# A change to a kernel

A Trainium2 kernel in raw Bass. Each change is traced through the code before it is run; then its result is given, and at the end why.

## The inputs

From the reference program:

~~~python
kernel_name = 'mk_perceiver_d4_seqx_r8_05fcd3'
~~~

The reference program's inputs, by name, type and shape:

~~~text
x: float32 [16, 64, 128]
ctx_1024: float32 [16, 1601, 128]
mask_BxS2_bk1: bool [16, 1601]
L0_xattn_Wq: float32 [128, 512]
L0_xattn_Wkv: float32 [128, 1024]
L0_xattn_Wo: float32 [512, 128]
L0_xattn_ln_x_g: float32 [128]
L0_xattn_ln_x_b: float32 [128]
L0_xattn_ln_l_g: float32 [128]
L0_xattn_ln_l_b: float32 [128]
L0_xattn_ln_o_g: float32 [128]
L0_xattn_ln_o_b: float32 [128]
L0_attn_Wq: float32 [64, 128]
L0_attn_Wk: float32 [64, 128]
L0_attn_Wv: float32 [128, 128]
L0_attn_Wog: float32 [128, 128]
L0_attn_Wi: float32 [8, 128]
L0_attn_bi: float32 [8]
L0_attn_Wf: float32 [8, 128]
L0_attn_bf: float32 [8]
L0_attn_ln_w: float32 [128]
L0_attn_ln_b: float32 [128]
L0_attn_Wout: float32 [128, 128]
L0_ffn_Wg: float32 [128, 8]
L0_ffn_W1: float32 [8, 128, 256]
L0_ffn_b1: float32 [8, 256]
L0_ffn_W2: float32 [8, 256, 128]
L0_ffn_b2: float32 [8, 128]
L1_xattn_W_q: float32 [128, 1024]
L1_xattn_W_k: float32 [128, 1024]
L1_xattn_W_v: float32 [128, 1024]
L1_xattn_W_o: float32 [1024, 128]
L1_xattn_b_o: float32 [128]
L1_attn_Wq: float32 [128, 128]
L1_attn_Wk: float32 [128, 128]
L1_attn_fc1_w: float32 [16, 1]
L1_attn_fc1_b: float32 [16]
L1_attn_fc2_w: float32 [128, 16]
L1_attn_fc2_b: float32 [128]
L1_ffn_w12: float32 [8, 512, 128]
L1_ffn_w3: float32 [8, 128, 256]
L1_ffn_gate_w: float32 [8, 128]
L2_xattn_Wq: float32 [128, 128]
L2_xattn_bq: float32 [128]
L2_xattn_Wk: float32 [128, 128]
L2_xattn_bk: float32 [128]
L2_xattn_Wv: float32 [128, 128]
L2_xattn_bv: float32 [128]
L2_attn_ln1_g: float32 [128]
L2_attn_ln1_b: float32 [128]
L2_attn_qkv_w: float32 [384, 128]
L2_attn_proj_w: float32 [128, 128]
L2_attn_proj_b: float32 [128]
L2_attn_pre_w: float32 [16, 16]
L2_attn_pre_b: float32 [16]
L2_attn_post_w: float32 [16, 16]
L2_attn_post_b: float32 [16]
L2_attn_ln2_g: float32 [128]
L2_attn_ln2_b: float32 [128]
L2_attn_fc1_w: float32 [512, 128]
L2_attn_fc1_b: float32 [512]
L2_attn_lnh_g: float32 [512]
L2_attn_lnh_b: float32 [512]
L2_attn_fc2_w: float32 [128, 512]
L2_attn_fc2_b: float32 [128]
L2_attn_gamma1: float32 [128]
L2_attn_gamma2: float32 [128]
L2_ffn_Wg: float32 [128, 8]
L2_ffn_bg: float32 [8]
L2_ffn_W1: float32 [8, 128, 512]
L2_ffn_b1: float32 [8, 512]
L2_ffn_W2: float32 [8, 512, 128]
L2_ffn_b2: float32 [8, 128]
L3_xattn_gamma_x: float32 [128]
L3_xattn_beta_x: float32 [128]
L3_xattn_gamma_l: float32 [128]
L3_xattn_beta_l: float32 [128]
L3_xattn_Wq: float32 [128, 512]
L3_xattn_Wkv: float32 [128, 1024]
L3_xattn_Wo: float32 [512, 128]
L3_attn_Wq_down: float32 [128, 1024]
L3_attn_Wk_down: float32 [128, 1024]
L3_attn_Wv_down: float32 [128, 1024]
L3_attn_Wq_up_c: float32 [64, 4]
L3_attn_Wq_up_e: float32 [64, 4]
L3_attn_Wk_up_c: float32 [64, 4]
L3_attn_Wk_up_e: float32 [64, 4]
L3_attn_Wv_up: float32 [64, 8]
L3_attn_Wc: float32 [128, 128]
L3_ffn_wf: float32 [128, 128]
L3_ffn_uf: float32 [128, 128]
L3_ffn_bf: float32 [128]
L3_ffn_wi: float32 [128, 128]
L3_ffn_ui: float32 [128, 128]
L3_ffn_bi: float32 [128]
L3_ffn_wc: float32 [128, 128]
L3_ffn_uc: float32 [128, 128]
L3_ffn_bc: float32 [128]
L3_ffn_wo: float32 [128, 128]
L3_ffn_uo: float32 [128, 128]
L3_ffn_bo: float32 [128]
L3_ffn_in_c: float32 [128]
~~~

## The kernel

This version passes the check below. Parts that the changes do not touch are left out, as marked.

~~~python
from contextlib import ExitStack
import numpy as np
import concourse.bass as bass
from concourse import mybir
ALU = mybir.AluOpType
ACT = mybir.ActivationFunctionType
AX = mybir.AxisListType.X
F32 = mybir.dt.float32
F32R = mybir.dt.float32r
BF16 = mybir.dt.bfloat16
U8 = mybir.dt.uint8
P = 128
D = 128
BATCHES = 16
SEQ = 64
TILES = BATCHES * SEQ // P
TOKENS = BATCHES * SEQ
CTX = 1601
BANK = 512
# ... lines 20 to 24 left out
    def sb(self, name, shape, dtype=F32):
        return self.ctx.enter_context(self.nc.sbuf_tensor(f"{self.name}_{name}", shape, dtype))
# ... lines 27 to 63 left out
        self.at, self.n, self.turn = 0, 0, 0
    def go_to(self, at, turn):
        self.at, self.n, self.turn = at, 0, turn
# ... lines 67 to 77 left out
def cross_attention_stage(core, name, w, heads, scale, normed=False, masked=False, rotary=False, out_norm=False):
    nc, lat = core.nc, core.lat
    NH, HD = heads, 64
    R = NH // 2
    GROUPS = R // 2
    GCOLS = 2 * P
    CT = -(-CTX // P)
    TAIL = CTX - (CT - 1) * P
    KEYS = CTX + (SEQ if normed else 0)
    tile_of_keys = [(k * P, min(P, CTX - k * P)) for k in range(CT)] + ([(CTX, SEQ)] if normed else [])
    KT = len(tile_of_keys)
    CHUNKS = [(c * BANK, min(BANK, KEYS - c * BANK)) for c in range(-(-KEYS // BANK))]
    CTX_CHUNKS = [(c * BANK, min(BANK, CTX - c * BANK)) for c in range(-(-CTX // BANK))]
    COLS = KEYS if rotary else KEYS + KEYS % 2
    SCORE_CHUNKS = [(c0, min(BANK, COLS - c0)) for c0, _ in CHUNKS]
    HALVES = [(0, 2 * BANK), (2 * BANK, KEYS - 2 * BANK)]
# ... lines 94 to 103 stand in the diff
        wv_rows, wo_rows = early_only.sb("wv_rows", [P, NH * HD]), early_only.sb("wo_rows", [P, R, D])
        wvT = early_only.sb("wvT", [P, R, D])
# ... lines 106 to 119 stand in the diff
        prob = s.sb("prob", [P, 2, KEYS])
        if rotary:
            queries = s.sb("queries", [P, 2, R * P])
        else:
            queries = s.sb("queries", [P, R * P])
            keys_hi, keys_lo = s.sb("keys_hi", [P, 2, COLS], F32R), s.sb("keys_lo", [P, 2, COLS], F32R)
            queries_hi, queries_lo = s.sb("queries_hi", [P, 2, R * P], F32R), s.sb("queries_lo", [P, 2, R * P], F32R)
# ... lines 127 to 129 left out
        outT = s.sb("outT", [P, TOKENS])
        if normed:
# ... lines 132 to 170 left out
        if normed:
# ... lines 172 to 175 left out
        if split_sums:
            rows_hi_ready, rows_ready = s.sem("rows_hi_ready"), s.sem("rows_ready")
            probs_hi, probs_lo = s.sem("probs_hi"), s.sem("probs_lo")
        if rotary:
            unturned_ready, crossed_ready, keys_turned = s.sem("unturned_ready"), s.sem("crossed_ready"), s.sem("keys_turned")
        else:
            hi_ready, keys_split, queries_split = s.sem("hi_ready"), s.sem("keys_split"), s.sem("queries_split")
        score_half, peak_ready, exp_done, prob_ready = (s.sem("score_half"), s.sem("peak_ready"), s.sem("exp_done"),
                                                        s.sem("prob_ready"))
        sums_done, sums_kept = s.sem("sums_done"), s.sem("sums_kept")
        act_full, act_free, dve_full, dve_free = s.sem("act_full"), s.sem("act_free"), s.sem("dve_full"), s.sem("dve_free")
# ... lines 187 to 194 stand in the diff
            if first:
                lane["A"].go_to(ACT_FIRST, ACT_FIRST)
                lane["D"].go_to(DVE_FIRST, 0)
            else:
                lane["A"].go_to(ACT_FIRST - ACT_MISSING + ACT_BATCH * b, ACT_FIRST - ACT_MISSING + ACT_BATCH * parity)
                lane["D"].go_to(DVE_FIRST - DVE_MISSING + DVE_BATCH * b, 0)
        def go_to_end(lane):
            for jobs, ln, first, missing, each in ((2 + QJOBS + ACT_PROJ, lane["A"], ACT_FIRST, ACT_MISSING, ACT_BATCH),
                                                   (2, lane["D"], DVE_FIRST, DVE_MISSING, DVE_BATCH)):
                at = first - missing + each * BATCHES - jobs
                ln.go_to(at, at)
# ... lines 206 to 210 left out
        def preceding(pair, parity, t):
            return (pair, parity, t - 1) if t else (pair - (1 - parity), 1 - parity, R - 1)
        def tile_number(pair, parity, t):
# ... lines 214 to 219 stand in the diff
                sp.dma_start(dst, src).then_inc(done, 16)
                loads[done] += 1
            def move_context(pair, parity, tiles, done, store=False):
                whole = (core.ctx_hat if (rotary or store) else core.w["ctx_1024"])[bass.ds(pair * 2 + parity, 1)]
# ... lines 224 to 230 left out
            def load_own(pair, parity):
                if normed:
# ... lines 233 to 272 left out
            if rotary:
                with nc.allow_non_contiguous_dma("head halves"):
                    for dst, src in ((wq, w["Wq"]), (wk, wk_src)):
                        for half in range(2):
                            for h in range(2):
                                at = half * SEQ + h * SEQ // 2
# ... lines 279 to 322 left out
        def _(pe):
# ... lines 324 to 333 left out
            def fold_weights(left, right, before):
                pe.wait_ge(w_kept, before)
                for f in range(QUADS_OF):
                    if f >= 2:
                        pe.wait_ge(w_kept, before + f - 1)
                    for odd in range(2):
                        part = slice(odd * SEQ, (odd + 1) * SEQ)
# ... lines 341 to 345 left out
            def fill(name):
                ln = lane[name]
                count = ln.count() - len(ln.banks) + 1
                if not isinstance(count, int) or count > 0:
                    pe.wait_ge(ln.free, count)
                return ln.bank()
            def filled(name, ins):
                ins.then_inc(lane[name].full, 1)
                lane[name].next()
            def turn_context(pair, parity, chunks):
# ... lines 356 to 360 left out
                for c in chunks:
                    c0, n = CTX_CHUNKS[c]
                    bank = fill("AD"[c % 2])
                    for k in range(c0 // P, -(-(c0 + n) // P)):
                        size = tile_of_keys[k][1]
# ... lines 366 to 369 left out
            def make_queries(pair, parity):
                own = yT[:, bass.ds((pair * 2 + parity) * SEQ, SEQ)]
# ... lines 372 to 377 left out
            def project(pair, parity, t):
                for c0, n in CHUNKS:
                    filled("A", nc.tensor.matmul(fill("A")[:, 0:n], wk[:, t, :], keysT[:, c0:c0 + n], start=True, stop=True))
            def scores(pair, parity, t, first=False):
                tile = tile_number(pair, parity, t)
                if not first:
                    pe.wait_ge(peak_ready if masked else exp_done, tile)
                own = slice(t * P, (t + 1) * P)
                if not rotary and t == 0:
                    pe.wait_ge(keys_split, pair * 2 + parity + 1)
                    pe.wait_ge(queries_split, pair * 2 + parity + 1)
                for c, (c0, n) in enumerate(SCORE_CHUNKS):
                    cols = slice(c0, c0 + n)
                    if rotary:
                        if c % 2 == 0:
                            pe.wait_ge(keys_turned, 2 * tile + c // 2 + 1)
                        mm = nc.tensor.matmul(score[:, cols], queries[:, parity, own], projected[:, t % 2, cols],
                                              start=True, stop=True)
                    else:
                        nc.tensor.matmul(score[:, cols], queries_hi[:, parity, own], keys_hi[:, parity, cols], start=True, stop=False)
                        nc.tensor.matmul(score[:, cols], queries_hi[:, parity, own], keys_lo[:, parity, cols], start=False, stop=False)
                        mm = nc.tensor.matmul(score[:, cols], queries_lo[:, parity, own], keys_hi[:, parity, cols],
                                              start=False, stop=True)
                    if c in (1, len(CHUNKS) - 1):
                        mm.then_inc(score_half, 1)
            def turn_probs(pair, parity, t, quads):
# ... lines 404 to 414 stand in the diff
                    for name, count in turned.items():
# ... lines 416 to 427 stand in the diff
                    if split_sums:
                        nc.tensor.matmul(sums[:, 0:GCOLS], rows_hi[0:n, parity, k, :], probs, start=(k == 0), stop=False)
                        nc.tensor.matmul(sums[:, 0:GCOLS], rows_lo[0:n, parity, k, :], probs, start=False, stop=False)
                        mm = nc.tensor.matmul(sums[:, 0:GCOLS], rows_hi[0:n, parity, k, :], probT_lo[0:n, group % 2, k, :],
                                              start=False, stop=(k == KT - 1))
                    else:
                        mm = nc.tensor.matmul(sums[:, 0:GCOLS], rows[0:n, parity, k, :], probs,
                                              start=(k == 0), stop=(k == KT - 1))
                if part == 1:
                    mm.then_inc(sums_done, 1)
            def output(pair, parity):
                pe.wait_ge(sums_kept, GROUPS * (pair * 2 + parity + 1))
                bank = fill("A")
# ... lines 441 to 443 left out
                filled("A", mm)
            def emptied(counts):
                for name in "AD":
                    pe.wait_ge(lane[name].free, counts[name])
            def prepared(last=False):
                return {name: lane[name].count() for name in "AD"}
            def batch(pair, parity, first=False, last=False):
                go_to_batch(lane, pair * 2 + parity, parity, first)
                before, after = preceding(pair, parity, 0)[0:2], following(pair, parity, R - 1)[0:2]
                turned = prepared()
                for t in range(R):
                    if rotary and t < R - 1:
                        project(*following(pair, parity, t))
                    scores(pair, parity, t, first and t == 0)
                    if rotary and t == R - 1 and not last:
                        emptied(keys_kept)
                        project(*after, 0)
                    if not (first and t == 0):
                        turn_probs(*preceding(pair, parity, t), (0, 1, 2))
                    prepares = t == CTX_SLOT and not last
                    if prepares:
                        turn_context(*after, (0, 2))
                    back, group, part = sums_of_slot(t)
                    if not (first and back):
# ... lines 468 to 474 stand in the diff
                        turn_probs(*preceding(pair, parity, t), (3,))
                    if t % 2 == 0:
                        turned = prepared()
# ... lines 478 to 480 left out
            if early:
                turn_context(0, 0, (0, 2, 1))
                turn_context(0, 0, (3,))
                emptied(prepared())
            pe.wait_ge(w_loaded, LOADS)
            if not rotary:
                turn_weights((wq_rows, wk_rows), 0)
            turn_tiles_pe(nc, pe, core.ident[:], y[:], lane_bank[0:2], y_ready, 1, y_turned)
            if not rotary:
# ... lines 490 to 497 left out
            emptied(prepared())
# ... lines 499 to 525 left out
        def _(act):
# ... lines 527 to 537 left out
            def keep_weights(turned, before):
                for j in range(len(turned) * QUADS_OF):
                    quad = j % QUADS_OF
                    act.wait_ge(w_turned, before + j + 1)
                    nc.scalar.copy(turned[j // QUADS_OF][:, 4 * quad:4 * quad + 4, :].rearrange("p i d -> p (i d)"),
                                   score[:, (j % 4) * BANK:(j % 4 + 1) * BANK]).then_inc(w_kept, 1)
# ... lines 544 to 551 left out
            def take():
                act.wait_ge(lane["A"].full, lane["A"].count() + 1)
                return lane["A"].bank()
            def emptied(ins):
                ins.then_inc(lane["A"].free, 1)
                lane["A"].next()
            def keep_own(pair, parity):
                if normed:
                    nc.scalar.copy(keysT[:, CTX:KEYS], yT[:, bass.ds((pair * 2 + parity) * SEQ, SEQ)])
            def keep_context():
                for c in range(0, len(CTX_CHUNKS), 2):
                    c0, n = CTX_CHUNKS[c]
                    bank = take()
                    emptied(nc.scalar.copy(keysT[:, c0:c0 + n], bank[:, 0:n]))
            def keep_queries(parity):
                for job in range(QJOBS):
                    bank = take()
                    if not rotary:
                        emptied(nc.scalar.copy(queries[:, job * BANK:(job + 1) * BANK], bank[:]))
                        continue
                    for q in range(4):
                        part = slice(32 * q, 32 * q + 32)
# ... lines 574 to 583 stand in the diff
                    act.wait_ge(rows_loaded[parity], 32 * (pair + 1))
                    nc.scalar.copy(rows_hi[:, parity], rows[:, parity]).then_inc(rows_hi_ready, 1)
                    return
                act.wait_ge(gained_ready, pair * 2 + parity + 1)
                nc.scalar.copy(rows[:, parity, 0:CT, :], gained[:]).then_inc(rows_ready, 1)
            def keep_projected(t):
                for c, (c0, n) in enumerate(CHUNKS):
                    bank = take()
                    emptied(nc.scalar.copy(unturned[:, t % 2, c0:c0 + n], bank[:, 0:n]))
                    if c in (1, len(CHUNKS) - 1):
                        act.drain().then_inc(unturned_ready, 1)
            def exps(pair, parity, t):
                act.wait_ge(peak_ready, tile_number(pair, parity, t) + 1)
# ... lines 597 to 609 stand in the diff
                                              bank[0:size, (k0 % 4) * P:(k0 % 4 + n) * P].rearrange("p (i r) -> p i r", r=P))
# ... lines 611 to 620 stand in the diff
            def keep_output(pair, parity):
                bank = take()
                dst = outT[:, bass.ds((pair * 2 + parity) * SEQ, SEQ)]
                if "b_o" in w:
                    emptied(nc.scalar.activation(dst, bank[:, 0:SEQ], ACT.Identity, bias=out_bias[:]))
                else:
                    emptied(nc.scalar.copy(dst, bank[:, 0:SEQ]))
            def batch(pair, parity, first=False, last=False, no_stats=False):
                go_to_batch(lane, pair * 2 + parity, parity, first)
                before, after = preceding(pair, parity, 0)[0:2], following(pair, parity, R - 1)[0:2]
                for t in range(R):
                    if t:
# ... lines 633 to 653 stand in the diff
                        keep_output(*before)
            if early:
                keep_context()
            if not rotary:
                keep_weights((wqT, wkT), 0)
            keep_turned_act(nc, act, yT, lane_bank[0:2], y_turned, 1, yT_kept)
            if not rotary:
# ... lines 661 to 663 left out
            if not early:
                keep_context()
            keep_queries(0)
# ... lines 667 to 673 stand in the diff
            if normed or split_sums:
                keep_rows(0, 0)
            if masked:
# ... lines 677 to 679 left out
            with act.Fori(1, LAST) as pair:
                batch(pair, 0)
                batch(pair, 1)
# ... lines 683 to 691 stand in the diff
            if out_norm:
                normalize_act(nc, act, core.eps(EPS_5), TILES, stats, var_ready, std_ready, 3)
        @block.gpsimd
        def _(pool):
            if normed:
# ... lines 697 to 703 left out
            if rotary:
                nc.gpsimd.memset(queries[:], 0.0)
            pool.drain()
            nc.gpsimd.memset(neg_peak[:], 0.0).then_inc(cleared, 1)
            if normed:
                pool.wait_ge(gains_loaded, GAINS)
            pool.wait_ge(w_loaded, LOADS)
            def make_xhat(b):
                pool.wait_ge(crstd_ready, b + 1)
                pool.wait_ge(xhat_stored, 32 * b)
                nc.gpsimd.tensor_tensor(xhat[:], raw[:], over_last(mean_var[:, :, 0], D), ALU.subtract).then_inc(raw_used, 1)
# ... lines 715 to 724 left out
            def turn_keys(pair, parity, t):
                tile = tile_number(pair, parity, t)
                for h, (c0, n) in enumerate(HALVES):
# ... lines 728 to 731 left out
                for h, (c0, n) in enumerate(HALVES):
# ... lines 733 to 735 left out
            def split_keys(b, parity):
                pool.wait_ge(hi_ready, 2 * (b + 1))
                nc.gpsimd.tensor_tensor(keys_lo[:, parity, :], keysT[:], keys_hi[:, parity, :], ALU.subtract).then_inc(keys_split, 1)
            def split_rows(b, parity):
# ... lines 740 to 758 stand in the diff
                        turn_keys(*following(pair, parity, t))
                    if masked and t == 0 and not last:
                        make_xhat(b + 1)
                        make_gained(b + 1, 0)
                        make_gained(b + 1, 1)
            if rotary:
                turn_keys(0, 0, 0)
            else:
                split_keys(0, 0)
            if split_sums:
# ... lines 769 to 771 left out
            with pool.Fori(1, LAST) as pair:
                batch(pair, 0)
                batch(pair, 1)
            batch(LAST, 0)
            batch(LAST, 1, last=True)
            if split_sums:
                low_probs(LAST, 1, R - 1)
        @block.vector
        def _(dve):
# ... lines 781 to 799 left out
            def emptied(ins):
                ins.then_inc(lane["D"].free, 1)
                lane["D"].next()
# ... lines 803 to 805 left out
            def make_first_xhat():
                dve.drain()
                nc.vector.tensor_tensor(xhat[:], raw[:], over_last(mean_var[:, :, 0], D), ALU.subtract).then_inc(raw_used, 1)
# ... lines 809 to 835 left out
            def split_queries(b, parity):
                dve.wait_ge(hi_ready, 2 * b + 1)
                nc.vector.tensor_tensor(queries_lo[:, parity, :], queries[:], queries_hi[:, parity, :], ALU.subtract)\
                    .then_inc(queries_split, 1)
# ... lines 840 to 861 left out
            def keep_probs(t, j):
                bank = take()
                for k0, n, size in full_tiles(QUADS[j]):
                    own = (slice(0, size), t // 2 % 2, slice(k0, k0 + n), slice(t % 2 * P, t % 2 * P + P))
                    source = bank[0:size, (k0 % 4) * P:(k0 % 4 + n) * P].rearrange("p (i r) -> p i r", r=P)
                    kept = nc.vector.tensor_copy(probT[own], source)
                    if split_sums:
                        dve.drain()
                        kept = nc.vector.tensor_tensor(probT_lo[own], source, probT[own], ALU.subtract)
                emptied(kept)
            def batch(pair, parity, first=False, last=False, no_stats=False):
                b = pair * 2 + parity
                go_to_batch(lane, b, parity, first)
                for t in range(R):
                    turns = not (first and t == 0)
                    rotates = rotary and not (last and t == R - 1)
                    if turns:
                        normalise(*preceding(pair, parity, t))
# ... lines 880 to 883 left out
                    if not rotary and t == R - 1 and not last:
                        split_queries(b + 1, 1 - parity)
# ... lines 886 to 888 left out
                    if turns:
                        keep_probs(preceding(pair, parity, t)[2], 1)
                    if masked and t == CTX_SLOT and not no_stats:
                        measure(b + 2)
                    if t == CTX_SLOT and not last:
# ... lines 894 to 900 stand in the diff
                nc.vector.memset(keysT[:, KEYS:COLS], 0.0)
            if masked:
                measure(0, first=True)
            if normed:
# ... lines 905 to 911 left out
            else:
                nc.vector.tensor_copy(square[:, 0, 0:1], y[:, 0, 0:1]).then_inc(y_ready, 1)
# ... lines 914 to 921 left out
            if rotary:
                dve.wait_ge(w_loaded, LOADS)
                cross_halves(0, 0, 0)
            else:
                split_queries(0, 0)
# ... lines 927 to 931 left out
            with dve.Fori(1, LAST) as pair:
                batch(pair, 0)
                batch(pair, 1)
            batch(LAST, 0, no_stats=True)
# ... lines 936 to 943 stand in the diff
            if out_norm:
                nc.vector.tensor_copy(y[:], turned)
                dve.drain()
                normalize_dve(nc, dve, y[:], y[:], square[:], stats, var_ready, std_ready, 3)
# ... lines 948 to 955 left out
def single_head_stage(core, name, w):
    nc, lat = core.nc, core.lat
    PAIRS = BATCHES // 2
    CT = -(-CTX // P)
    TAIL = CTX - (CT - 1) * P
    tile_of_keys = [(k * P, min(P, CTX - k * P)) for k in range(CT)]
    CHUNKS = [(c * BANK, min(BANK, CTX - c * BANK)) for c in range(-(-CTX // BANK))]
    HALVES = [(0, 2 * BANK), (2 * BANK, CTX - 2 * BANK)]
    QUADS = [list(range(q, min(q + 4, CT))) for q in range(0, CT, 4)]
    SCALE = D ** -0.5
    with ExitStack() as ctx:
        s = Stage(nc, ctx, name)
        y, square, yT = s.sb("y", [P, TILES, D]), s.sb("square", [P, TILES, D]), s.sb("yT", [P, TOKENS])
        stats = s.sb("stats", [P, 4, TILES])
        staged = s.sb("staged", [P, 2, 2, CT, D])
        rows = s.sb("rows", [P, 2, 2, CT, D])
        keysT = s.sb("keysT", [P, 2, CTX])
        prob, probT = s.sb("prob", [P, CTX]), s.sb("probT", [P, CT, P])
        zeros = s.sb("zeros", [P, D])
        queries = s.sb("queries", [P, P])
# ... lines 976 to 995 left out
        DVE_FIRST, DVE_PAIR = 4, 4 + 2
# ... lines 997 to 1006 left out
        def _(sp):
            def load_staged(pair, parity):
                for h in range(2):
# ... lines 1010 to 1012 left out
                    sp.dma_start(staged[0:TAIL, parity, h, CT - 1, :], src[(CT - 1) * P:CTX]).then_inc(staged_loaded[parity], 16)
# ... lines 1014 to 1030 left out
        def _(pe):
# ... lines 1032 to 1043 left out
            def fill(name):
                ln = lane[name]
                count = ln.count() - len(ln.banks) + 1
                if not isinstance(count, int) or count > 0:
                    pe.wait_ge(ln.free, count)
                return ln.bank()
            def filled(name, ins):
                ins.then_inc(lane[name].full, 1)
                lane[name].next()
            def emptied(counts=None):
                for name in "AD":
                    pe.wait_ge(lane[name].free, counts[name] if counts else lane[name].count())
            def turn_context(pair, parity, jobs):
                if jobs[0] == (0, 0):
                    pe.wait_ge(staged_loaded[parity], 64 * (pair + 1))
                for h, c in jobs:
                    c0, n = CHUNKS[c]
                    bank = fill("AD"[c % 2])
                    for k in range(c0 // P, -(-(c0 + n) // P)):
                        size = tile_of_keys[k][1]
# ... lines 1064 to 1067 left out
                filled("A", nc.tensor.matmul(fill("A")[:, 0:P], fold_qk[:], yT[:, bass.ds(pair * P, P)], start=True, stop=True))
# ... lines 1069 to 1130 left out
        def _(act):
# ... lines 1132 to 1138 left out
            nc.scalar.copy(query_bias[:], score[:, BANK + D:BANK + D + 1]).then_inc(w_kept, 1)
            act.drain()
            def take():
                act.wait_ge(lane["A"].full, lane["A"].count() + 1)
                return lane["A"].bank()
            def emptied(ins):
                ins.then_inc(lane["A"].free, 1)
                lane["A"].next()
# ... lines 1147 to 1159 left out
            def keep_probs():
                for j in (0, 2):
                    bank = take()
                    for k0, n, size in full_tiles(QUADS[j]):
                        kept = nc.scalar.copy(probT[0:size, k0:k0 + n, :].rearrange("p i r -> p (i r)"),
                                              bank[0:size, (k0 % 4) * P:(k0 % 4 + n) * P])
                    emptied(kept)
# ... lines 1167 to 1209 left out
        def _(dve):
            lane = lanes()
            normalize_dve(nc, dve, y[:], lat[:], square[:], stats, var_ready, std_ready, 1).then_inc(y_ready, 1)
# ... lines 1213 to 1217 left out
            def emptied(ins):
                ins.then_inc(lane["D"].free, 1)
                lane["D"].next()
# ... lines 1221 to 1235 left out
            def keep_probs():
                for j in (1, 3):
                    bank = take()
                    for k0, n, size in full_tiles(QUADS[j]):
                        kept = nc.vector.tensor_copy(probT[0:size, k0:k0 + n, :].rearrange("p i r -> p (i r)"),
                                                     bank[0:size, (k0 % 4) * P:(k0 % 4 + n) * P])
                    emptied(kept)
# ... lines 1243 to 1261 left out
    first, rest, cand, top = work[:, 0], work[:, 1], work[:, 2], work[:, 3]
# ... lines 1263 to 1279 left out
def moe_stage(core, name, kind, wg, w1, b1, w2, b2, bg=None):
# ... lines 1281 to 1285 left out
    with ExitStack() as ctx:
        s = Stage(nc, ctx, name)
        y = s.sb("y", [P, TILES, D])
        square = s.sb("square", [P, TILES, D])
        yT = s.sb("yT", [P, TOKENS])
# ... lines 1291 to 1423 left out
        def _(act):
            normalize_act(nc, act, core.eps(EPS_5), TILES, stats, var_ready, std_ready, 1)
            for half in range(2):
                act.wait_ge(y_turned, half + 1)
                nc.scalar.copy(yT[:, half * BANK:(half + 1) * BANK], aux[half][:]).then_inc(yT_ready, 1)
# ... lines 1429 to 1467 left out
        def _(dve):
            normalize_dve(nc, dve, y[:], lat[:], square[:], stats, var_ready, std_ready, 1).then_inc(y_ready, 1)
# ... lines 1470 to 1481 left out
            nc.vector.tensor_tensor(prob[:], gate[:], over_last(peak, E), ALU.subtract).then_inc(shifted, 1)
# ... lines 1483 to 1541 left out
        turn = nc.tensor.transpose(banks[t // 4][:, (t % 4) * P:(t % 4 + 1) * P], source[:, t, :], ident)
# ... lines 1543 to 1554 left out
def mlstm_stage(core, name, w):
    nc, lat = core.nc, core.lat
    NH, DQK, DV, CAP = 8, 8, 16, 15.0
# ... lines 1558 to 1560 left out
    with ExitStack() as ctx:
        s = Stage(nc, ctx, name)
        y, square, yT = s.sb("y", [P, TILES, D]), s.sb("square", [P, TILES, D]), s.sb("yT", [P, TOKENS])
# ... lines 1564 to 1582 left out
        bank = [s.ps(f"bank{i}", [P, BANK]) for i in range(8)]
# ... lines 1584 to 1621 left out
        def _(pe):
            pe.wait_ge(loaded, 16 * LOADS)
            at = 0
# ... lines 1625 to 1660 left out
        def _(act):
            normalize_act(nc, act, core.eps(EPS_5), TILES, stats, var_ready, std_ready, 1)
            act.wait_ge(w_turned, 2)
            at = 0
# ... lines 1665 to 1698 left out
        def _(dve):
            normalize_dve(nc, dve, y[:], lat[:], square[:], stats, var_ready, std_ready, 1).then_inc(y_ready, 1)
            dve.wait_ge(loaded, 16 * LOADS)
            dve.wait_ge(proj_kept, TILES)
            for n, c in enumerate((IG, FG)):
                last = nc.vector.tensor_tensor(proj[:, :, :, c], proj[:, :, :, c], over_tiles(gate_bias[:, n, :], TILES),
# ... lines 1705 to 1758 left out
            for half in range(2):
                own = slice(half * DV // 2, (half + 1) * DV // 2)
                last = nc.vector.tensor_tensor(h_seq[:, :, own].rearrange("p t v -> p v t"),
# ... lines 1762 to 1774 left out
            for half in range(2):
                part = lat[:, 4 * half:4 * half + 4, :]
                nc.vector.tensor_tensor(part, part, bank[4 + half][:].rearrange("p (t d) -> p t d", d=D), ALU.add)
def causal_exp_stage(core, name, w):
    nc, lat = core.nc, core.lat
    INNER = 16
    with ExitStack() as ctx:
        s = Stage(nc, ctx, name)
        y, square, yT = s.sb("y", [P, TILES, D]), s.sb("square", [P, TILES, D]), s.sb("yT", [P, TOKENS])
# ... lines 1784 to 1802 left out
        bank = [s.ps(f"bank{i}", [P, BANK]) for i in range(6)]
# ... lines 1804 to 1880 left out
        def _(dve):
            normalize_dve(nc, dve, y[:], lat[:], square[:], stats, var_ready, std_ready, 1).then_inc(y_ready, 1)
# ... lines 1883 to 1908 left out
            for h in range(2):
                part = lat[:, 4 * h:4 * h + 4, :]
                nc.vector.tensor_tensor(part, part, bank[4 + h][:].rearrange("p (t d) -> p t d", d=D), ALU.add)
def projected_mlp_stage(core, name, w):
    nc, lat = core.nc, core.lat
    HID = 512
    C = HID // P
    with ExitStack() as ctx:
        s = Stage(nc, ctx, name)
        x, z, square, zT = (s.sb("x", [P, TILES, D]), s.sb("z", [P, TILES, D]), s.sb("square", [P, TILES, HID]),
# ... lines 1919 to 1927 left out
        bank = [s.ps(f"bank{i}", [P, BANK]) for i in range(8)]
# ... lines 1929 to 2014 left out
        def _(dve):
# ... lines 2016 to 2051 left out
            def normalise(t):
                nc.vector.tensor_scalar(hid[:, t, :], hid[:, t, :], mean_var[:, t, 0:1], rstd[:, t:t + 1],
                                        ALU.subtract, ALU.mult).then_inc(hid_ready, 1)
# ... lines 2055 to 2072 left out
def latent_attention_stage(core, name, w):
    nc, lat = core.nc, core.lat
    NH, L, DH, DHE = 16, 64, 8, 4
    KINDS = ("q", "k", "v")
    UP = 3 * DHE
    WIDTH = (UP, UP, DH)
    AT = (0, NH * UP, 2 * NH * UP)
    DV = DH + 1
    with ExitStack() as ctx:
        s = Stage(nc, ctx, name)
        y, square, yT = s.sb("y", [P, TILES, D]), s.sb("square", [P, TILES, D]), s.sb("yT", [P, TOKENS])
# ... lines 2084 to 2093 left out
        parity = s.sb("parity", [P, D])
# ... lines 2095 to 2103 left out
        probT = s.sb("probT", [P, 2, NH // 2, P])
        mixed, mixedT = s.sb("mixed", [P, TILES, D]), s.sb("mixedT", [P, TOKENS])
        score = [s.ps(f"score{i}", [P, NH * SEQ]) for i in range(2)]
        bank = [s.ps(f"bank{i}", [P, BANK]) for i in range(4)]
# ... lines 2108 to 2140 left out
        def _(pe):
# ... lines 2142 to 2152 left out
            for n in range(3):
                for pair in range(NH // 2):
                    at = AT[n] + pair * 2 * WIDTH[n]
# ... lines 2156 to 2231 left out
        def _(act):
# ... lines 2233 to 2249 left out
            for j in range(4):
                act.wait_ge(rot_turned, j + 1)
                nc.scalar.copy((qT if j < 2 else kT)[:, (j % 2) * BANK:(j % 2 + 1) * BANK], bank[j][:]).then_inc(rotT_kept, 1)
# ... lines 2253 to 2271 left out
        def _(dve):
            normalize_dve(nc, dve, y[:], lat[:], square[:], stats, var_ready, std_ready, 1).then_inc(y_ready, 1)
            dve.wait_ge(up_loaded, 16 * UP_LOADS)
            for half in range(2):
                own = up[half * L:(half + 1) * L, 0:2, half]
# ... lines 2277 to 2294 left out
            for j in range(4):
                dve.wait_ge(v_done, j + 1)
                for b in range(4):
                    last = nc.vector.tensor_tensor(v_diag[:, 4 * j + b, :, 0:DH],
# ... lines 2299 to 2301 left out
            def shift(t):
# ... lines 2303 to 2309 left out
                nc.vector.tensor_tensor(rows, rows, over_last(peak[:, t % 2, :], SEQ), ALU.subtract).then_inc(shifted, 1)
# ... lines 2311 to 2325 left out
            for half in range(2):
                part = lat[:, 4 * half:4 * half + 4, :]
                nc.vector.tensor_tensor(part, part, bank[2 + half][:].rearrange("p (t d) -> p t d", d=D), ALU.add)
def gated_recurrence_stage(core, name, w):
# ... lines 2330 to 2332 left out
    F, I, G = 0, 1, 2
    with ExitStack() as ctx:
        s = Stage(nc, ctx, name)
        y, square, yT = s.sb("y", [P, TILES, D]), s.sb("square", [P, TILES, D]), s.sb("yT", [P, TOKENS])
# ... lines 2337 to 2344 left out
        bank = [s.ps(f"bank{i}", [P, BANK]) for i in range(8)]
# ... lines 2346 to 2421 left out
        def _(dve):
            normalize_dve(nc, dve, y[:], lat[:], square[:], stats, var_ready, std_ready, 1).then_inc(y_ready, 1)
# ... lines 2424 to 2434 left out
            for half in range(2):
                dve.wait_ge(out_turned, half + 1)
                part = lat[:, 4 * half:4 * half + 4, :]
# ... lines 2438 to 2470 left out
STAGES = {
    "L0_xattn": lambda core, w: cross_attention_stage(core, "L0_xattn", weights(w, "L0_xattn"), heads=8, scale=1 / 64,
                                                      normed=True, masked=True, out_norm=True),
# ... lines 2474 to 2484 left out
    "L3_xattn": lambda core, w: cross_attention_stage(core, "L3_xattn", weights(w, "L3_xattn"), heads=8, scale=1 / 8,
                                                      normed=True, rotary=True),
# ... lines 2487 to 2496 left out
        core = Core(nc, lat, ident, small)
        core.w = w
        core.ctx_hat = nc.dram_tensor("context_normalised", (BATCHES, CTX, D), F32, kind="Internal").ap()
# ... lines 2500 to 2526 left out
~~~

## The check

Each version is built for the chip and then run in the instruction-level simulator with its race detector on. The run must end, and the outputs must be finite and agree with the reference within bounds. A version can fail by a data race, a semaphore race, a deadlock, NaN or inf, wrong values, a read of memory that it has not written, or a refusal by the build. The simulator fills memory that was never written with NaN and refuses most reads of bytes that still belong to an earlier tile.

## Change 1, to the kernel above

~~~diff
--- before.py
+++ after.py
@@ -94,10 +94,12 @@
     QUADS = [list(range(q, min(q + 4, KT))) for q in range(0, KT, 4)]
     PARTS = [range(0, 7), range(7, KT)]
     QJOBS = 1 if rotary else NH // 8
+    split_sums = not normed
     CTX_SLOT = R - 2
+    QUERY_SLOT = CTX_SLOT - 1 if split_sums else CTX_SLOT
     KEPT_SLOT = 3
     LAST = BATCHES // 2 - 1
-    split_sums = not normed
+    ACT_QUADS, DVE_QUADS = ((0, 2, 3), (1,)) if split_sums else ((0, 2), (1, 3))
     with ExitStack() as ctx, ExitStack() as before_batches:
         s = Stage(nc, ctx, name)
         early_only = Stage(nc, before_batches, name)
@@ -106,14 +108,18 @@
         if not rotary:
             wq_rows, wk_rows = early_only.sb("wq_rows", [P, NH * HD]), early_only.sb("wk_rows", [P, NH * HD])
             wqT, wkT = early_only.sb("wqT", [P, R, D]), early_only.sb("wkT", [P, R, D])
+        if split_sums:
+            y, square = early_only.sb("y", [P, TILES, D]), early_only.sb("square", [P, TILES, D])
         before_batches.close()
+        if not split_sums:
+            y, square = s.sb("y", [P, TILES, D]), s.sb("square", [P, TILES, D])
         if split_sums:
             probT, probT_lo = s.sb("probT", [P, 2, KT, GCOLS], F32R), s.sb("probT_lo", [P, 2, KT, GCOLS], F32R)
-            turned_act = s.sb("turned_act", [P, 2, 2, BANK])
+            turned_act = s.sb("turned_act", [P, 2, KT, P])
             rows_hi, rows_lo = s.sb("rows_hi", [P, 2, KT, D], F32R), s.sb("rows_lo", [P, 2, KT, D], F32R)
         else:
             probT = s.sb("probT", [P, 2, KT, GCOLS])
-        y, square, yT = s.sb("y", [P, TILES, D]), s.sb("square", [P, TILES, D]), s.sb("yT", [P, TOKENS])
+        yT = s.sb("yT", [P, TOKENS])
         stats = s.sb("stats", [P, 4, TILES])
         rows = s.sb("rows", [P, 2, KT, D])
         keysT = s.sb("keysT", [P, COLS])
@@ -187,8 +193,8 @@
         out_turned = s.sem("out_turned")
         ACT_PROJ = len(CHUNKS) if rotary else 0
         ACT_FIRST, DVE_FIRST = 2 + QJOBS + ACT_PROJ, 2
-        ACT_BATCH, DVE_BATCH = (2 + ACT_PROJ) * R + 2 + QJOBS + 1, 2 * R + 2
-        ACT_MISSING, DVE_MISSING = 2 + 1, 2
+        ACT_BATCH, DVE_BATCH = (len(ACT_QUADS) + ACT_PROJ) * R + 2 + QJOBS + 1, len(DVE_QUADS) * R + 2
+        ACT_MISSING, DVE_MISSING = len(ACT_QUADS) + 1, len(DVE_QUADS)
         def lanes():
             return {"A": Lane(lane_bank[0:2], act_full, act_free), "D": Lane(lane_bank[2:3], dve_full, dve_free)}
         def go_to_batch(lane, b, parity, first):
@@ -214,6 +220,8 @@
             return (pair * 2 + parity) * R + t
         loads = {gains_loaded: 0, w_loaded: 0, late_loaded: 0}
         block = s.block()
+        def staged(t, j):
+            return turned_act[:, t % 2, QUADS[j][0]:QUADS[j][-1] + 1, :]
         @block.sync
         def _(sp):
             def load(dst, src, done):
@@ -404,11 +412,12 @@
                 if 0 in quads:
                     pe.wait_ge(prob_ready, tile_number(pair, parity, t) + 1)
                 for j in quads:
-                    bank = fill("AD"[j % 2])
+                    name = "A" if j in ACT_QUADS else "D"
+                    bank = fill(name)
                     for i, k in enumerate(QUADS[j]):
                         c0, n = tile_of_keys[k]
                         turn = nc.tensor.transpose(bank[0:n, i * P:(i + 1) * P], prob[:, t % 2, c0:c0 + n], core.ident[:])
-                    filled("AD"[j % 2], turn)
+                    filled(name, turn)
             def sum_context(pair, parity, group, part, turned):
                 b = pair * 2 + parity
                 if part == 0:
@@ -416,12 +425,13 @@
                         pe.wait_ge(lane[name].free, count)
                     if split_sums:
                         pe.wait_ge(rows_ready, b + 1)
-                        pe.wait_ge(probs_lo, 2 * tile_number(pair, parity, 2 * group + 1) + 2)
                     if normed:
                         pe.wait_ge(rows_ready, b + 1)
                         pe.wait_ge(own_loaded[parity], 16 * (pair + 1))
                     if not (isinstance(b, int) and b == 0 and group == 0):
                         pe.wait_ge(sums_kept, b * GROUPS + group)
+                if split_sums:
+                    pe.wait_ge(probs_lo, 3 * tile_number(pair, parity, 2 * group + 1) + (1, 3)[part])
                 for k in PARTS[part]:
                     n = tile_of_keys[k][1]
                     probs = probT[0:n, group % 2, k, :]
@@ -468,7 +478,9 @@
                         sum_context(*(before if back else (pair, parity)), group, part, turned)
                     if prepares:
                         turn_context(*after, (1,))
+                    if t == QUERY_SLOT and not last:
                         make_queries(*after)
+                    if prepares:
                         turn_context(*after, (3,))
                         keys_kept = prepared()
                     if not (first and t == 0):
@@ -574,10 +586,12 @@
                         kept = nc.scalar.copy(queries[part, parity, :].rearrange("p (t h i) -> p t h i", h=2, i=SEQ)[:, :, q % 2, :],
                                               bank[part, 0:R * SEQ].rearrange("p (t i) -> p t i", i=SEQ))
                     emptied(kept)
-            def split_high(parity, dve_jobs):
+            def split_queries(parity):
+                act.drain()
+                nc.scalar.copy(queries_hi[:, parity, :], queries[:]).then_inc(hi_ready, 1)
+            def split_keys(parity, dve_jobs):
                 act.drain()
                 act.wait_ge(dve_free, dve_jobs)
-                nc.scalar.copy(queries_hi[:, parity, :], queries[:]).then_inc(hi_ready, 1)
                 nc.scalar.copy(keys_hi[:, parity, :], keysT[:]).then_inc(hi_ready, 1)
             def keep_rows(pair, parity):
                 if split_sums:
@@ -597,13 +611,14 @@
                 nc.scalar.activation(prob[:, t % 2, :], unmasked[:] if masked else score[:, 0:KEYS], ACT.Exp, bias=neg_peak[:, t % 2:t % 2 + 1],
                                      scale=scale, accum_out=rsum[:, t % 2:t % 2 + 1]).then_inc(exp_done, 1)
             def keep_probs(pair, parity, t, quads):
-                for n, j in enumerate(quads):
+                for j in quads:
                     bank = take()
                     if split_sums:
-                        tile, columns = tile_number(pair, parity, t), len(QUADS[j]) * P
+                        tile, size = tile_number(pair, parity, t), tile_of_keys[QUADS[j][-1]][1]
                         if not isinstance(tile, int) or tile >= 2:
-                            act.wait_ge(probs_lo, 2 * (tile - 2) + n + 1)
-                        emptied(nc.scalar.copy(turned_act[:, t % 2, n, 0:columns], bank[:, 0:columns]))
+                            act.wait_ge(probs_lo, 3 * (tile - 2) + ACT_QUADS.index(j) + 1)
+                        emptied(nc.scalar.copy(staged(t, j)[0:size], bank[0:size, 0:len(QUADS[j]) * P]
+                                               .rearrange("p (i r) -> p i r", r=P)))
                         continue
                     for k0, n, size in full_tiles(QUADS[j]):
                         kept = nc.scalar.copy(probT[0:size, t // 2 % 2, k0:k0 + n, t % 2 * P:t % 2 * P + P],
@@ -611,10 +626,10 @@
                     emptied(kept)
             def split_probs(t, quads):
                 act.drain()
-                for n, j in enumerate(quads):
-                    nc.scalar.copy(probT[:, t // 2 % 2, QUADS[j][0]:QUADS[j][-1] + 1, t % 2 * P:t % 2 * P + P],
-                                   turned_act[:, t % 2, n, 0:len(QUADS[j]) * P].rearrange("p (i r) -> p i r", r=P))\
-                        .then_inc(probs_hi, 1)
+                for j in quads:
+                    size = tile_of_keys[QUADS[j][-1]][1]
+                    nc.scalar.copy(probT[0:size, t // 2 % 2, QUADS[j][0]:QUADS[j][-1] + 1, t % 2 * P:t % 2 * P + P],
+                                   staged(t, j)[0:size]).then_inc(probs_hi, 1)
             def keep_sums(pair, parity, group):
                 act.wait_ge(sums_done, (pair * 2 + parity) * GROUPS + group + 1)
                 nc.scalar.copy(mixed[:, group * GCOLS:(group + 1) * GCOLS], sums[:, 0:GCOLS]).then_inc(sums_kept, 1)
@@ -633,21 +648,34 @@
                         back, group, part = sums_of_slot(t - 1)
                         if part == 1 and not (first and back):
                             keep_sums(*(before if back else (pair, parity)), group)
-                    if not rotary and t == R - 1 and not last:
-                        split_high(1 - parity, lane["D"].at + 2 * (t - (1 if first else 0)) + 2)
+                    if not (rotary or split_sums) and t == R - 1 and not last:
+                        split_queries(1 - parity)
+                        split_keys(1 - parity, lane["D"].at + len(DVE_QUADS) * (t - (1 if first else 0)) + 2)
                     if masked and t == 3 and not no_stats:
                         context_root(pair * 2 + parity + 2)
                     if rotary and not (last and t == R - 1):
                         keep_projected(following(pair, parity, t)[2])
+                    ready_first = (0,) if split_sums and t != CTX_SLOT else (0, 2)
                     if not (first and t == 0):
-                        keep_probs(*preceding(pair, parity, t), (0, 2))
+                        keep_probs(*preceding(pair, parity, t), ready_first)
                     exps(pair, parity, t)
-                    if split_sums and not (first and t == 0):
-                        split_probs(preceding(pair, parity, t)[2], (0, 2))
-                    if t == CTX_SLOT and not last:
+                    if not (first and t == 0) and 2 not in ready_first:
+                        keep_probs(*preceding(pair, parity, t), (2,))
+                    prepares = t == CTX_SLOT and not last
+                    if split_sums and prepares:
+                        split_probs(t - 1, (0, 2))
+                    if prepares:
                         keep_own(*after)
                         keep_context()
+                    if t == QUERY_SLOT and not last:
                         keep_queries(1 - parity)
+                        if split_sums:
+                            split_queries(1 - parity)
+                    if split_sums and prepares:
+                        split_keys(1 - parity, lane["D"].at + len(DVE_QUADS) * (t + 1 - (1 if first else 0)) + 2)
+                    if split_sums and not (first and t == 0):
+                        keep_probs(*preceding(pair, parity, t), (3,))
+                        split_probs(preceding(pair, parity, t)[2], (3,) if prepares else ACT_QUADS)
                     if t == KEPT_SLOT and (normed or split_sums) and not last:
                         keep_rows(*after)
                     if t == KEPT_SLOT and not first:
@@ -667,7 +695,8 @@
             if rotary:
                 keep_projected(0)
             else:
-                split_high(0, DVE_FIRST)
+                split_queries(0)
+                split_keys(0, DVE_FIRST)
             act.wait_ge(late_loaded, LATE)
             keep_weights((wvT,), QK_JOBS)
             keep_folded(fold_vo, QK_JOBS + QUADS_OF)
@@ -683,9 +712,9 @@
             batch(LAST, 0, no_stats=True)
             batch(LAST, 1, last=True, no_stats=True)
             go_to_end(lane)
-            keep_probs(LAST, 1, R - 1, (0, 2))
+            keep_probs(LAST, 1, R - 1, ACT_QUADS)
             if split_sums:
-                split_probs(R - 1, (0, 2))
+                split_probs(R - 1, ACT_QUADS)
             keep_sums(LAST, 1, GROUPS - 2)
             keep_sums(LAST, 1, GROUPS - 1)
             keep_output(LAST, 1)
@@ -740,19 +769,24 @@
                 pool.wait_ge(rows_hi_ready, b + 1)
                 nc.gpsimd.tensor_tensor(rows_lo[:, parity], rows[:, parity], rows_hi[:, parity], ALU.subtract)\
                     .then_inc(rows_ready, 1)
-            def low_probs(pair, parity, t):
-                for n, j in enumerate((0, 2)):
-                    pool.wait_ge(probs_hi, 2 * tile_number(pair, parity, t) + n + 1)
-                    own = (slice(0, P), t // 2 % 2, slice(QUADS[j][0], QUADS[j][-1] + 1), slice(t % 2 * P, t % 2 * P + P))
-                    staged = turned_act[:, t % 2, n, 0:len(QUADS[j]) * P].rearrange("p (i r) -> p i r", r=P)
-                    nc.gpsimd.tensor_tensor(probT_lo[own], staged, probT[own], ALU.subtract).then_inc(probs_lo, 1)
+            def low_probs(pair, parity, t, quads=ACT_QUADS):
+                for j in quads:
+                    n = ACT_QUADS.index(j)
+                    pool.wait_ge(probs_hi, len(ACT_QUADS) * tile_number(pair, parity, t) + n + 1)
+                    size = tile_of_keys[QUADS[j][-1]][1]
+                    own = (slice(0, size), t // 2 % 2, slice(QUADS[j][0], QUADS[j][-1] + 1), slice(t % 2 * P, t % 2 * P + P))
+                    nc.gpsimd.tensor_tensor(probT_lo[own], staged(t, j)[0:size], probT[own], ALU.subtract).then_inc(probs_lo, 1)
             def batch(pair, parity, first=False, last=False):
                 b = pair * 2 + parity
                 for t in range(R):
-                    if not rotary and t == R - 1 and not last:
+                    if split_sums and t == CTX_SLOT and not last:
+                        low_probs(pair, parity, t - 1, (0, 2))
                         split_keys(b + 1, 1 - parity)
-                    if split_sums and not (first and t == 0):
+                        low_probs(pair, parity, t - 1, (3,))
+                    elif split_sums and not (first and t == 0):
                         low_probs(*preceding(pair, parity, t))
+                    elif not (rotary or split_sums) and t == R - 1 and not last:
+                        split_keys(b + 1, 1 - parity)
                     if split_sums and t == KEPT_SLOT and not last:
                         split_rows(b + 1, 1 - parity)
                     if rotary and not (last and t == R - 1):
@@ -894,7 +928,7 @@
                         keep_context(1 - parity)
                     if rotary and t < 2 and not last:
                         make_gained(b + 1, t)
-                    if turns:
+                    if turns and 3 in DVE_QUADS:
                         keep_probs(preceding(pair, parity, t)[2], 3)
             dve.wait_ge(cleared, 2)
             if COLS > KEYS:
@@ -936,8 +970,8 @@
             batch(LAST, 1, last=True, no_stats=True)
             go_to_end(lane)
             normalise(LAST, 1, R - 1)
-            keep_probs(R - 1, 1)
-            keep_probs(R - 1, 3)
+            for j in DVE_QUADS:
+                keep_probs(R - 1, j)
             dve.wait_ge(late_loaded, LATE)
             dve.wait_ge(out_turned, 1)
             turned = score[:, 0:TOKENS].rearrange("p (t d) -> p t d", d=D)
~~~

### Trace

1. Hunks in order.
   - Constants: QUERY_SLOT, ACT_QUADS and DVE_QUADS are added.
   - `y`, `square` move into the early-only region when `split_sums`. `turned_act` becomes `[P, 2, KT, P]`.
   - ACT/DVE_BATCH and ACT/DVE_MISSING are derived from the quad tuples. `staged(t, j)` is new.
   - PE `turn_probs` puts quad 3 on lane A. `sum_context` waits on `probs_lo` by thirds, in both parts. `make_queries` sits at QUERY_SLOT.
   - ACT: `split_high` is divided, `keep_probs`/`split_probs` take quad 3, and the batch is reordered.
   - ACT prologue and tail follow. Pool `low_probs` takes quads and `split_keys` moves to CTX_SLOT. DVE drops quad 3.

2. Sizes. For a stage with `split_sums`, KEYS = 1601, KT = 13, QUADS are 0-3, 4-7, 8-11 and 12, and quad 3 has 65 rows. For the normed stages ACT_QUADS = (0, 2) and DVE_QUADS = (1, 3). `2 + 1` and `2` then come back unchanged, and so does the D name for quad 3.

3. Space and aliasing. `turned_act` goes from 8192 to 13312 B, and 8192 B of `y` and `square` leave the persistent part, a net 3072 B less. With R = 8 the seven weight buffers take 28672 B, `y` 28672..32768 and `square` 32768..36864. probT and probT_lo cover 0..53248. With R = 4 the pair sits at 14336..22528, inside probT. Could a probT write hit a live `y`? The first such writes are for tile 0 in slot 1. They need transposes of `prob` on PE, issued after `turn_tiles_pe(... y[:] ...)` and after scores(0). The Trainium skill's TensorE page says MATMULs start and complete in program order. DVE's own use of `y` and `square` precedes its `y_ready` increment, which PE consumes. `measure` and `make_xhat` belong to `masked` stages. The printed tail touches `y` only under `out_norm`, as a fresh write after `out_turned`. Lines 948-955 are left out.

4. Lane A order. In QUERY_SLOT, PE fills q0, q2, queries, q3. ACT takes `(0,)`, exps, `(2,)`, `keep_queries`, `(3,)`: the same. In CTX_SLOT, PE fills q0, q2, c0, c2, then c1 and c3 on D, then q3. ACT takes `(0, 2)`, `keep_context`, `(3,)`: the same. In the last batch `prepares` is false, and both sides do q0, q2, q3. In slot KEPT_SLOT the output job follows q3 on ACT; the PE side is in lines 478-480, left out.

5. Counts. The first batch makes ACT_BATCH - 4 A jobs (three probs and one output missing). Batch 1 starts at ACT_FIRST - 4 + ACT_BATCH, which is continuous. The bank turn repeats after two batches, an even number of jobs, so the two banks agree. D: R - 1 + 2 jobs after DVE_FIRST = 2 gives R + 3, and the formula 1 + (R + 2) gives R + 3. The end formula subtracts 2 + QJOBS and 2, the context and query jobs missing from the last batch.

6. ACT `split_keys` waits for `lane["D"].at + 1 * (t + 1 - first) + 2` in slot t = R - 2. D jobs by then are one quad per slot 0..t (one fewer if first), plus c1 and c3. The value is exactly the release of c3. With R = 8, first: 2 + 6 + 2 = 10, and DVE has released 2 + 6 + 2. Is there a ring? DVE reaches c3 after q1 and c1. PE reaches c3 after c0 and c2, whose fills need q0 and q2 released, and ACT did that before waiting. PE's sum in that slot waits on a tile already split in an earlier slot, as far as the placement of `turned` shows; `sums_of_slot` itself is left out. No ring forms.

7. `probs_hi` and `probs_lo`. ACT increments per tile in the order 0, 2, 3. In CTX_SLOT it does `split_probs(t - 1, (0, 2))`, `split_keys`, then (3,). Pool waits 3*tile + 1, + 2, then `hi_ready` 2*(b+1), then + 3. The orders match and each semaphore has one incrementing engine. A drain precedes each split, so the staged bytes are complete.

8. Does part 0 read too early? It reads k = 0..6. Quad 0 needs `probs_lo` at 3*tile + 1. Quad 1 is DVE's and is closed by the `free` counts in `turned`. The even tile of the group is complete, its three increments being lower. Part 1 reads k = 7..12 and waits + 3, which covers quads 2 and 3. High halves are ordered through pool's wait on `probs_hi`.

9. Reuse. `staged(t, j)` is rewritten after `probs_lo` 3*(tile-2) + index + 1, pool's read of the same quad two tiles back. probT of group g is rewritten by ACT in slot 2g + 1, after `keep_sums` for the part 1 of slot 2g; that rests on the slot mapping inferred above. Pool's low write follows ACT's high write. DVE's quad 1 comes behind scores issued after that sum.

10. Queries moved earlier. `keep_queries` in slot R - 3 (1 when R = 4) overwrites the single `queries`. DVE's `split_queries(b)` reads it before `queries_split` reaches b + 1. PE scores in slot 0 wait for that, and ACT's exps(0) follows `peak_ready`. This is ordered before slot 1. `queries_hi[1 - parity]` was last read by the scores of batch b - 1, also finished. `hi_ready` is 2b' + 1 for queries and 2b' + 2 for keys. DVE at R - 1 waits 2(b+1) + 1, pool waits 2(b+1), where its b is already b + 1: consistent.

11. `keysT`. Pool and ACT now read it in CTX_SLOT. The next writes come one batch later, behind `keys_split`, PE scores and then `peak_ready` or `score_half`. DVE's c1 and c3 reach pool through ACT's `dve_free` wait and `hi_ready`.

12. Operands. `staged(t, 3)[0:65]` is [65, 1, 128], matching the bank view `[0:65, 0:128]` rearranged and probT[0:65, ., 12:13, 128 columns]. GpSimd reads SBUF only, which the PSUM page requires. Rows 65..127 of tile 12 are neither written nor read, PE using `0:n`.

13. `prob` reuse: exps(t) now runs before q2 of tile t - 1 is copied. It writes `prob[:, t % 2]`, the other half. Transposes of tile t - 2 ended before scores(t), which exps waits on through the peak.

14. Tail: ACT takes (0, 2, 3), DVE takes 1, pool takes all three. PE's tail is in left-out lines; any call naming all quads in rising order matches.

15. Forecast: nothing printed fails. The riskiest new access is the first write of probT/probT_lo over the aliased `y` and `square`, closed by `turn_tiles_pe` standing before `scores` in PE's order. Next is part 0's earlier read, closed by `(1, 3)[part]` with the `free` counts. The remaining doubt lies in left-out uses of `y` and in PE's tail. A pass is expected.

Verdict before the run: it passes the check (chance of passing: 82 in 100).

### Result

The version failed with a data race.

~~~text
RaceCondition: Single-core race (core 0)
WRITE(L0_xattn_wq_rows) without proper synchronization with prior op READ(L0_xattn_square) which is DVE instruction #13, but this WRITE is only synchronized with DVE instructions through #0. The current op is SDMA packets on HWDGE queue of SP (qSPDynamicHW) engines 0,1,2,3,4,5,6,7,8,9,10,11,12,13,14,15 (#10 on engine 0).
Prior Instruction I-2235 : DVE BNStatsAggregate out=[dt.float32@L0_xattn_square_set+518:[[1024, 128], [1, 2]]] in=[dt.float32@L0_xattn_square_set+512:[[1024, 128], [1, 6]]] 
Current Instruction I-90 :  SP DMACopy out=[dt.float32@L0_xattn_wq_rows_set:[[512, 128], [1, 512]]] in=[dt.float32@in_L0_xattn_Wq_set:[[512, 128], [1, 512]]] queue=qSPDynamicHW mode=Copy oob_is_err=True cce_op=AluOpType.bypass single_packet=False ant_dge_precooked=True  update:S[L0_xattn_w_loaded]+=16
~~~

## Trying a fix

The SP load of `wq_rows` overwrites `square` while DVE #13, a BNStatsAggregate, may still read it; the load is ordered only behind DVE #0. `L0_xattn` is normed, so `split_sums` is false. The weights occupy the early region from offset 0 in 2048 B steps: `wv_rows`, `wo_rows`, `wvT`, then `wq_rows` at 6144..8192. After `before_batches.close()`, the change allocates the normed `y` first, at 0..4096, and `square` at 4096..8192. The named read, at `square` element 512, starts at byte 6144, exactly `wq_rows`. Previously `probT`, 28672 B, covered all 14336 B of early weights before `y` was placed. A repair must restore that order. Moving the allocation behind the normed `probT` does so and cures the rotary stage too; waits on the loads would not protect live `y`.

~~~diff
--- before.py
+++ after.py
@@ -112,6 +112,4 @@
             y, square = early_only.sb("y", [P, TILES, D]), early_only.sb("square", [P, TILES, D])
         before_batches.close()
-        if not split_sums:
-            y, square = s.sb("y", [P, TILES, D]), s.sb("square", [P, TILES, D])
         if split_sums:
             probT, probT_lo = s.sb("probT", [P, 2, KT, GCOLS], F32R), s.sb("probT_lo", [P, 2, KT, GCOLS], F32R)
@@ -120,4 +118,5 @@
         else:
             probT = s.sb("probT", [P, 2, KT, GCOLS])
+            y, square = s.sb("y", [P, TILES, D]), s.sb("square", [P, TILES, D])
         yT = s.sb("yT", [P, TOKENS])
         stats = s.sb("stats", [P, 4, TILES])
~~~

The normed stages regain `probT`, `y`, `square`, `yT` in the original order, so `y` and `square` start at 28672, beyond the early weights, and the total is unchanged. No count moves. The `split_sums` stages keep their early `y` and `square`, beside the weights rather than over them. The remaining risk is a second fault there, in the reordered quad 3 or in left-out uses of `y`; the printed waits appear to close those, so a pass is likely. Chance of passing: 85 in 100.

The patched version passed the check.

The pass bears out the cause, and no second fault showed; the patched version was not run on a chip. The patch cures the fault by placement, adding no wait. The try is too strict in one place. The old order is not the only repair: any place clear of the early weights, such as after `yT`, would remove this overlap. Waits could protect `square` too, by holding each load that lands on it until its early use has ended (not run). It keeps the early `y` and `square` of the `split_sums` stages and gives up no part of the change or overlap. The same line serves the rotary `L3_xattn`, whose own collision was not tested alone.

## Why change 1 failed

Memory freed by `before_batches.close()` may be reused only where the old tenant's accesses and the new tenant's are ordered, between a DMA and an engine by a semaphore, and neither overwrites bytes that the other still needs. That rule comes from the message and the code. Before the change, the normed `probT` took those bytes, with its first writes much later. A chip could be harmed too: the Trainium skill's overview calls unsynchronised access to the same memory a real hazard, so weights or statistics could be corrupted (not run).

The trace in hindsight. Step 3 went wrong. It followed only the `split_sums` branch, placing `y` and `square` after the weights. It left out the other branch, `if not split_sums:` with `y, square = s.sb(...)`, although step 2 had just taken up the normed stages. The move of that allocation ahead of `probT` was never checked for those stages; step 1's list of the hunks leaves it out as well.

Step 3's sums for the split stages recount correctly (28672, 53248, net 3072 less), but they answer only for those stages. Step 15 inherits the gap: its "nothing printed fails" is false, since the allocation line stands in the diff, and it names `probT` and `probT_lo` over `y` and `square` as the riskiest alias, while the failing one was `square` over a weight buffer.

`L3_xattn`, also normed, would have put `y` over `wv_rows` and `wo_rows`, and `square` over `wvT`; whether those pairs race was not run.

To carry over. When a change moves an allocation across the close of a temporary region, or reorders the allocations that follow the close as here, lay out the byte offsets for every configuration of the stage. For each new overlap, find what orders every access of the old tenant, the early loads included, against those of the new one, and check that no bytes still needed are overwritten.
